# A change to a kernel

A Trainium2 kernel in raw Bass for eight cores. Each change is traced through the code before it is run; then its result is given, and at the end why.

## The inputs

From the reference program:

~~~python
kernel_name = 'mk_macaron_d1_jaxref_r8_21c69f'
_drawn_inputs = setup_inputs
def setup_inputs(seed: int=0):
    np.random.seed(seed)
    _w = jnp.asarray
    def _L0_attn_setup():
        import jax, jax.numpy as jnp
        import numpy as np
        HIDDEN = 256
        HEADS = 16
        HEAD_DIM = HIDDEN // HEADS
        key = jax.random.key(seed)
        kx, kq, kk, kv, ko = jax.random.split(key, 5)
        s = 1.0 / np.sqrt(HIDDEN)
        return {'x': jax.random.normal(kx, (2, 256, HIDDEN), dtype=jnp.float32), 'Wq': jax.random.normal(kq, (HIDDEN, HIDDEN), dtype=jnp.float32) * s, 'Wk': jax.random.normal(kk, (HIDDEN, HIDDEN), dtype=jnp.float32) * s, 'Wv': jax.random.normal(kv, (HIDDEN, HIDDEN), dtype=jnp.float32) * s, 'Wo': jax.random.normal(ko, (HIDDEN, HIDDEN), dtype=jnp.float32) * s}
    _L0_attn_in = _L0_attn_setup()
    def _L0_ffn_setup():
        import jax, jax.numpy as jnp
        import numpy as np
        HID = 256
        INTER = 1024
        NEXP = 8
        TOPK = 2
        EPS = 1e-05
        def _mock_fused_moe(x, selected_experts, routing_weights, expert_weight):
            y = jnp.einsum('bsh,hd->bsd', x, expert_weight)
            scale = routing_weights.sum(axis=-1, keepdims=True)
            return y * scale
        key = jax.random.key(seed)
        ks = jax.random.split(key, 6)
        s = lambda fan_in: 1.0 / np.sqrt(fan_in)
        return {'hidden_states': jax.random.normal(ks[0], (4, 512, HID), dtype=jnp.float32), 'gate_w': jax.random.uniform(ks[1], (HID, NEXP), jnp.float32, -s(HID), s(HID)), 'up_w': jax.random.uniform(ks[2], (HID, INTER), jnp.float32, -s(HID), s(HID)), 'down_w': jax.random.uniform(ks[3], (INTER, HID), jnp.float32, -s(INTER), s(INTER)), 'expert_weight': jax.random.normal(ks[4], (HID, HID), dtype=jnp.float32), 'ln_gamma': jnp.ones((HID,), jnp.float32), 'ln_beta': jnp.zeros((HID,), jnp.float32)}
    _L0_ffn_in = _L0_ffn_setup()
    _d = {'L0_attn_x': _L0_attn_in['x'], 'L0_attn_Wq': _L0_attn_in['Wq'], 'L0_attn_Wk': _L0_attn_in['Wk'], 'L0_attn_Wv': _L0_attn_in['Wv'], 'L0_attn_Wo': _L0_attn_in['Wo'], 'L0_ffn_gate_w': _L0_ffn_in['gate_w'], 'L0_ffn_up_w': _L0_ffn_in['up_w'], 'L0_ffn_down_w': _L0_ffn_in['down_w'], 'L0_ffn_expert_weight': _L0_ffn_in['expert_weight'], 'L0_ffn_ln_gamma': _L0_ffn_in['ln_gamma'], 'L0_ffn_ln_beta': _L0_ffn_in['ln_beta']}
    _x0 = _d['L0_attn_x']
    _d['L0_attn_x'] = jax.random.normal(jax.random.fold_in(jax.random.key(seed), 1), (1, 2048, 256), dtype=_x0.dtype)
    del _x0
    return _d
def setup_inputs(seed=0):
    import zlib
    import numpy as np
    out = dict(_drawn_inputs(seed))
    spreads = {'L0_ffn_ln_gamma': (1.0, 0.2), 'L0_ffn_ln_beta': (0.0, 0.1)}
    factors = {}
    for name, (base, spread) in spreads.items():
        noise = np.random.default_rng([zlib.crc32(name.encode()), seed]).standard_normal(out[name].shape)
        drawn = base * np.exp(spread * noise) if base else spread * noise
        out[name] = jnp.asarray(drawn.astype(out[name].dtype))
    for name, factor in factors.items():
        out[name] = (out[name] * factor).astype(out[name].dtype)
    return out
~~~

## The kernel

This version passes the check below. Parts that the changes do not touch are left out, as marked.

~~~python
from contextlib import ExitStack
from concourse import mybir
F32 = mybir.dt.float32
F32R = mybir.dt.float32r
BF16 = mybir.dt.bfloat16
ALU = mybir.AluOpType
ACT = mybir.ActivationFunctionType
AX = mybir.AxisListType
CORES = 8
P = 128
S = 2048
D = 256
I = 1024
E = 8
H = 16
DH = D // H
KC = D // P
IC = I // P
CH = 512
NC = S // CH
TC = CH // P
NT = S // P
OWN = S // CORES
OT = OWN // P
HALF = P * CORES
OTHERS = CORES - 1
TILES = HALF // P
HOME = {(0, 0): 0, (2, 0): 1}
G = 4
NG = H // G
YW = D + E
PARTS = 6 * DH
NSH = 3
NPR = 4
EPS = 1e-5
LOWEST = -3.0e38
SCALE = float(DH) ** -0.5
KB = 1024
OWNC = NC
TURN_AFTER = 3
TURN_B = 5
T1_AFTER = H + G + TURN_AFTER + 1
LAG = 3
def tiles_of(c):
    return TC if c < NC else OT
def first_query(t, kt):
    n = kt - TILES * t
    return 0 if n < 1 else P * (n - 1) // OTHERS // 2 * 2
def last_query(t, kt):
    n = kt - TILES * t
    return P if n < 1 else (P * n - 1) // OTHERS + 1
# ... lines 52 to 69 left out
        for at, g in turns:
# ... lines 71 to 74 left out
    def feed(rows, n, kind):
        while n > 0 and rows:
            step, t, *what = rows.pop(0)
            if step != "pause":
                add((kind, *what) if step == "max" else (step, t, *what))
            n -= step in ("max", "pause")
            while rows and rows[0][0] not in ("max", "pause"):
                add(rows.pop(0))
# ... lines 83 to 101 left out
    def statistics(kind, c):
        for j in range(tiles_of(c) if kind == "a" else TC):
            add(("stats", kind, c, j))
        add(("mean", kind, c))
    def normal_rows(kind, c):
        add(("root", kind, c))
        add(("rows", kind, c))
# ... lines 109 to 230 left out
ORDER, STEPS = make_order()
def numbered(*kinds):
    found = [e for e in ORDER if e[0] in kinds]
    return {e: n for n, e in enumerate(found)}
TURN = numbered("turn")
LN = {e[1:3]: n for e, n in numbered("mean").items()}
UP_RING = numbered("up", "k", "max0")
Y_RING = numbered("down", "v")
SHARED = {e: n for n, e in enumerate(e for e in ORDER if e[0] in ("q", "mturn", "accT", "attT", "proj")
                                     or e[0] == "turn" and e[3] == 0)}
MOE_RING = numbered("moe", "max0m", "s")
MAX0 = numbered("max0", "max0m")
MAX1 = numbered("max1")
MTURN = numbered("mturn")
GROUP_END = {(t, g): n + 1 for n, (t, g, kt) in enumerate(STEPS)}
def build(nc, x_in, need_col, need_row, wqT, wkT, wvT, woT, gate_w, up_w, down_w, expert_w, gamma, beta, out):
    def at(name, kb, shape, dt):
        return nc.alloc_sbuf_tensor_at(name, shape, dt, offset=16512 + int(kb * KB))
    with ExitStack() as ctx:
        def sem(name):
            return ctx.enter_context(nc.semaphore(name))
# ... lines 252 to 255 left out
        small = 6.5 * KB
        def tiny(name, shape, dt=F32):
            nonlocal small
            size = 4 if dt == F32 else 2
            for k in shape[1:]:
                size *= k
            t = at(name, small / KB, shape, dt)
            small += -(-size // 32) * 32
            return t
# ... lines 265 to 285 left out
        WU, WG = KC * I, KC * YW
        wall = at("wall", 7.9375, [P, 2 * (WU + WG)], F32R)
        wu = [wall[:, k * WU:(k + 1) * WU].rearrange("p (c n) -> p c n", c=KC) for k in range(2)]
        o = 2 * WU
        wg = [wall[:, o + k * WG:o + (k + 1) * WG].rearrange("p (c n) -> p c n", c=KC) for k in range(2)]
        wd = at("wd", 28.0625, [P, IC, D], F32)
        x = at("x", 44.0625, [P, 2, TC, D], F32)
        xn = at("xn", 52.0625, [P, TC, D], F32)
        xT = [[at(f"xT{b}{k}", 56.0625 + 8 * b + 4 * k, [P, KC, CH], F32R) for k in range(2)] for b in range(2)]
        hT = at("hT", 72.0625, [P, IC, CH], F32)
        K_late = [at(f"K{2 + k}", 72.0625 + 16 * k, [P, H, CH], BF16) for k in range(2)]
        relu = at("relu", 104.0625, [P, 2, CH], F32)
        pr = at("pr", 104.0625, [P, NPR, G, P], F32)
        moe = at("moe", 112.0625, [P, 2, D], F32)
        y = at("y", 114.0625, [P, 2, D], F32)
        yh = at("yh", 116.0625, [P, 2, D], F32)
        wp = [[at(f"wp{m}{k}", 118.0625 + 4 * m + 2 * k, [P, KC, D], F32R) for k in range(2)] for m in range(3)]
        parts = at("parts", 130.0625, [P, 2, 3, CH], BF16)
        rest = at("rest", 136.0625, [P, 2, CH], F32)
        K_early = [at(f"K{k}", 140.0625 + 16 * k, [P, H, CH], BF16) for k in range(2)]
# ... lines 306 to 309 left out
        V = at("V", 172.0625, [P, NT, H, DH + 1], F32)
        Q = at("Q", 189.0625, [P, OT, H, P], BF16)
        x_own = at("x_own", 197.0625, [P, OT, D], F32)
        ahead = at("ahead", 199.0625, [P, TILES, P], BF16)
        queries = at("queries", 201.0625, [P, P], F32)
        q_parts = at("q_parts", 202.0625, [P, 3, KC, P], BF16)
        q_rest = at("q_rest", 203.5625, [P, KC, P], F32)
        wo = at("wo", 52.0625, [P, KC, D], F32)
        sums = at("sums", 204.5625, [P, G, P], F32)
        att = at("att", 201.0625, [P, D], F32)
        attT = at("attT", 203.5625, [P, KC, P], F32)
        ident16 = at("ident16", 206.5625, [P, P], BF16)
        ones = at("ones", 204.5625, [NSH, CH], BF16)
        K = K_early + K_late
        ps = ctx.enter_context(nc.psum_tensor("ps", [P, 8, CH], F32))
        k_parts_d = nc.dram_tensor("k_parts_d", (NC, 3, D, CH), BF16).ap()
        q_parts_d = nc.dram_tensor("q_parts_d", (OT, 3, D, P), BF16).ap()
        tile_loaded = [sem(f"tile_loaded{k}") for k in range(TC)]
        x_loaded = [sem(f"x_loaded{c}") for c in range(NC)]
        wu_loaded, wu2_loaded, wd_loaded, wg_loaded = (sem(n) for n in ("wu_loaded", "wu2_loaded", "wd_loaded", "wg_loaded"))
        wp_loaded, wo_loaded, gb_loaded, need_loaded = (sem(n) for n in ("wp_loaded", "wo_loaded", "gb_loaded", "need_loaded"))
        consts_ready, iota_ready, masks_ready = sem("consts_ready"), sem("iota_ready"), sem("masks_ready")
        w_hi, w_lo, gb_ready, eps_ready, act_own = (sem(n) for n in ("w_hi", "w_lo", "gb_ready", "eps_ready", "act_own"))
        ones_ready, v_ones = sem("ones_ready"), sem("v_ones")
        dve, pool = sem("dve"), sem("pool")
        stats_done, mv_ready, sd_ready, xn_ready = (sem(n) for n in ("stats_done", "mv_ready", "sd_ready", "xn_ready"))
        turned, xT_hi, xT_lo = (sem(n) for n in ("turned", "xT_hi", "xT_lo"))
        up_done, relu_done, hid_done = (sem(n) for n in ("up_done", "relu_done", "hid_done"))
        moe_done, y_done, route_ready, moe_scaled, y_summed = (
            sem(n) for n in ("moe_done", "y_done", "route_ready", "moe_scaled", "y_summed"))
        mv2_ready, sd2_ready, yh_ready, x_beta, x_done = (sem(n) for n in ("mv2_ready", "sd2_ready", "yh_ready", "x_beta", "x_done"))
        out_stored = sem("out_stored")
        pj_done, part_h, rest_done, part_m, part_l = (sem(n) for n in ("pj_done", "part_h", "rest_done", "part_m", "part_l"))
        vj_done, v_done = sem("vj_done"), sem("v_done")
        parts_stored = sem("parts_stored")
        q_parts_stored = sem("q_parts_stored")
        k_stacked = [sem(f"k_stacked{c}") for c in range(NC)]
        ones_loaded = [sem(f"ones_loaded{c}") for c in range(NC)]
        q_done, q_part_h, q_rest_done, q_part_m, q_part_l = (
            sem(n) for n in ("q_done", "q_part_h", "q_rest_done", "q_part_m", "q_part_l"))
        q_stacked = [sem(f"q_stacked{t}") for t in range(OT)]
        max0_full, max0_free, max1_full, max1_free = (sem(n) for n in ("max0_full", "max0_free", "max1_full", "max1_free"))
        top_ready, m_parts_ready, top_turned, mrow_ready = (sem(n) for n in ("top_ready", "m_parts_ready", "top_turned", "mrow_ready"))
        acc_zeroed = sem("acc_zeroed")
        qk_done, exp_done, pv_done = (sem(n) for n in ("qk_done", "exp_done", "pv_done"))
        acc_out, acc_turned, att_ready, att_turned, attT_ready = (
            sem(n) for n in ("acc_out", "acc_turned", "att_ready", "att_turned", "attT_ready"))
        proj_done, x2_ready = sem("proj_done"), sem("x2_ready")
        def x_tile(c, j):
            if c == OWNC:
                return x_own[:, j]
            if (c, j) in HOME:
                return x_own[:, HOME[c, j]]
            return x[:, c % 2, j]
        def chunk_of(v):
            return min(v // TC, OWNC), v - TC * min(v // TC, OWNC)
        def width(c):
            return P * tiles_of(c)
        def hidden(c):
            return hT_own if c == OWNC else hT
        def diagonal(e):
            t, g, kt = STEPS[e]
            return kt >= CORES * t
        SPLIT_FFN = 3
        K_STACK = 16 * 3
        Q_STACK = 16 * 6
        SCORE = PARTS + NSH
# ... lines 377 to 392 left out
        def ring_of(event):
            return MOE_RING if event in MOE_RING else UP_RING
        def bank_of(event):
            return 6 + MOE_RING[event] % 2 if event in MOE_RING else 2 + UP_RING[event] % 2
        def ring_free(ring, event):
            n = ring[event]
            if n < 2:
                return None
            kind, *what = next(e for e, m in ring.items() if m == n - 2)
            if kind == "up":
                return relu_done, IC * what[0] + what[1] + 1
            if kind == "k":
                return rest_done, KC * what[0] + what[1] + 1
            if kind in ("max0", "max0m"):
                return max0_free, MAX0[(kind, *what)] + 1
            if kind == "moe":
                return moe_scaled, what[0] + 1
            if kind == "s":
                return exp_done, what[0] + 1
            if kind == "down":
                return y_summed, what[0] + 1
            return v_done, TC * what[0] + what[1] + 1
        block = ctx.enter_context(nc.Block())
        @block.sync
        def _(sp):
            def load_rows(c):
                first = 1 if (c, 0) in HOME else 0
                if first:
                    sp.dma_start(x_tile(c, 0), x_in[c * CH:c * CH + P, :]).then_inc(x_loaded[c], 16)
                sp.dma_start(x[:, c % 2, first:], x_in[c * CH + first * P:(c + 1) * CH, :].rearrange("(t p) d -> p t d", p=P)).then_inc(x_loaded[c], 16)
            for k in range(TC):
                sp.dma_start(x_tile(0, k), x_in[k * P:(k + 1) * P, :]).then_inc(tile_loaded[k], 16)
            half = I // 2
            for k, loaded in enumerate((wu_loaded, wu2_loaded)):
                sp.dma_start(raw_u[:, :, k * half:(k + 1) * half],
                             up_w.rearrange("(c p) n -> p c n", p=P)[:, :, k * half:(k + 1) * half]).then_inc(loaded, 16)
            sp.dma_start(raw_g[:, :, 0:D], expert_w.rearrange("(c p) n -> p c n", p=P)).then_inc(wg_loaded, 16)
            sp.dma_start(raw_g[:, :, D:YW], gate_w.rearrange("(c p) n -> p c n", p=P)).then_inc(wg_loaded, 16)
            sp.dma_start(wd[:], down_w.rearrange("(c p) n -> p c n", p=P)).then_inc(wd_loaded, 16)
            load_rows(1)
            sp.dma_start(gam[:], gamma.rearrange("(a d) -> a d", a=1).broadcast_to([P, D])).then_inc(gb_loaded, 16)
            sp.dma_start(bet[:], beta.rearrange("(a d) -> a d", a=1).broadcast_to([P, D])).then_inc(gb_loaded, 16)
            for m, w in enumerate((wqT, wkT, wvT)):
                sp.dma_start(raw_w[:, m], w.rearrange("(c p) n -> p c n", p=P)).then_inc(wp_loaded, 16)
            sp.dma_start(need[:], need_col).then_inc(need_loaded, 16)
            sp.dma_start(mask[:], need_row.rearrange("(a k) -> a k", a=1).broadcast_to([P, HALF])).then_inc(need_loaded, 16)
            def ones_rows(c):
                sp.wait_ge(ones_ready, 1)
                sp.dma_start(K[c][PARTS:SCORE], ones[:].rearrange("r (a s) -> r a s", a=1).broadcast_to([NSH, H, CH])).then_inc(ones_loaded[c], 16)
            for event in ORDER:
                kind, *what = event
                if kind == "rows" and what[0] == "b":
                    c = what[1]
                    if c + 2 < NC:
                        sp.wait_ge(xn_ready, LN[("b", c)] + 1)
                        load_rows(c + 2)
                elif kind == "k2":
                    c, w = what
                    if w == 0:
                        if c == 0:
                            sp.wait_ge(w_hi, SPLIT_FFN + 3)
                            sp.wait_ge(w_lo, SPLIT_FFN + 3)
                        if c >= 2:
                            sp.wait_ge(y_done, NT)
                        if c < 3:
                            ones_rows(c)
                        if c == 2:
                            ones_rows(3)
                    sp.wait_ge(part_l, KC * c + w + 1)
                    sp.dma_start(k_parts_d[c, :, w * P:(w + 1) * P].rearrange("a d s -> d a s"), parts[:, w]).then_inc(parts_stored, 16)
                elif kind == "stack":
                    c = what[0]
                    sp.wait_ge(parts_stored, 16 * KC * (c + 1))
                    r = 0
                    for n in (3, 2, 1):
                        sp.dma_start(K[c][r:r + n * DH].rearrange("r h s -> r (h s)"),
                                     k_parts_d[c, 0:n].rearrange("a (d h) s -> (a d) (h s)", h=H)).then_inc(k_stacked[c], 16)
# ... lines 470 to 484 left out
            for j in range(OT):
                sp.wait_ge(x_done, NT + j + 1)
                sp.dma_start(out[j * P:(j + 1) * P, :], x_own[:, j, :]).then_inc(out_stored, 16)
            sp.wait_ge(out_stored, 16 * OT)
        @block.gpsimd
        def _(gp):
            count = [0]
            def link(ins):
                count[0] += 1
                ins.then_inc(pool, 1)
                gp.wait_ge(pool, count[0])
            link(nc.gpsimd.memset(ident[:], 0.0))
            nc.gpsimd.affine_select(out=ident[:], in_=ident[:], compare_op=ALU.not_equal, fill=1.0, base=0,
                                    pattern=[[-1, P]], channel_multiplier=1).then_inc(consts_ready, 1)
            nc.gpsimd.iota(query_row[:], [[1, 1]], base=0, channel_multiplier=1,
                           allow_small_or_imprecise_dtypes=True).then_inc(iota_ready, 1)
            nc.gpsimd.iota(queries[:], [[1, P]], base=0, channel_multiplier=0,
                           allow_small_or_imprecise_dtypes=True).then_inc(iota_ready, 1)
            nc.gpsimd.memset(V[:, :, :, DH:DH + 1], 1.0).then_inc(v_ones, 1)
            def beta(v):
                c, j = chunk_of(v)
                gp.wait_ge(gb_ready, 2)
                gp.wait_ge(xn_ready, LN[("a", c)] + 1)
                nc.gpsimd.tensor_tensor(x_tile(c, j), x_tile(c, j), bet[:], ALU.add).then_inc(x_beta, 1)
            for event in ORDER:
                kind, *what = event
                if kind == "moe":
                    beta(what[0])
                elif kind == "k2":
                    n = KC * what[0] + what[1]
                    gp.wait_ge(part_m, n + 1)
                    nc.gpsimd.tensor_tensor(parts[:, n % 2, 2], rest[:, n % 2], parts[:, n % 2, 1], ALU.subtract).then_inc(part_l, 1)
                elif kind == "q2":
                    gp.wait_ge(q_part_m, what[0] + 1)
                    nc.gpsimd.tensor_tensor(q_parts[:, 2], q_rest[:], q_parts[:, 1], ALU.subtract).then_inc(q_part_l, 1)
                elif kind == "top":
                    t, g = what
                    n = NG * t + g
                    gp.wait_ge(top_ready, n + 1)
                    if n:
                        gp.wait_ge(top_turned, n)
                    link(nc.gpsimd.tensor_scalar(mneg[:], mcol[:, t, G * g:G * g + G], -1.0, None, ALU.mult))
                    link(nc.gpsimd.tensor_copy(m_parts[:, 0], mneg[:]))
                    link(nc.gpsimd.tensor_tensor(mrest[:], mneg[:], m_parts[:, 0], ALU.subtract))
                    link(nc.gpsimd.tensor_copy(m_parts[:, 1], mrest[:]))
                    nc.gpsimd.tensor_tensor(m_parts[:, 2], mrest[:], m_parts[:, 1], ALU.subtract).then_inc(m_parts_ready, 1)
        @block.scalar
        def _(act):
            def weight_hi(dst, src, loaded, n):
                act.wait_ge(loaded, n)
                nc.scalar.copy(dst, src).then_inc(w_hi, 1)
            def square(c, u):
                act.wait_ge(relu_done, u + 1)
                if u % IC == 0 and c:
                    act.wait_ge(y_done, TC * c)
                nc.scalar.activation(hidden(c)[:, u % IC], relu[:, u % 2, 0:width(c)], ACT.Square).then_inc(hid_done, 1)
            def root(ln, n):
                act.wait_ge(mv_ready, ln + 1)
                nc.scalar.activation(sd[:, 0:n], mv[:, 0:n, 1], ACT.Sqrt, bias=eps_t[:, 0:1]).then_inc(sd_ready, 1)
            def turned_hi(event):
                c, h = event[2:]
                n = TURN[event]
                act.wait_ge(turned, n + 1)
                nc.scalar.copy(xT[c % 2][0][:, :, OWN * h:OWN * h + OWN], ps[:, event[3], :].rearrange("p (k n) -> p k n", k=KC)).then_inc(xT_hi, 1)
            act.wait_ge(eps_ready, 1)
            nc.scalar.activation(scratch[:], eps_t[:], ACT.Sqrt).then_inc(act_own, 1)
            for event in ORDER:
# ... lines 552 to 566 left out
                elif kind == "up":
                    c, i = what
                    u = IC * c + i
                    if c == 0 and i == 2:
                        weight_hi(wg[0], raw_g[:], wg_loaded, 32)
                    act.wait_ge(up_done, u + 1)
                    if u >= 2:
                        act.wait_ge(hid_done, u - 1)
                    if c == OWNC and i == 0:
                        act.wait_ge(pv_done, len(STEPS))
                    nc.scalar.activation(relu[:, u % 2, 0:width(c)], ps[:, bank_of(event), 0:width(c)], ACT.Relu).then_inc(relu_done, 1)
                    if i:
                        square(c, u - 1)
                    if i == IC - 1:
                        square(c, u)
                elif kind == "moe":
                    v = what[0]
                    act.wait_ge(route_ready, v + 1)
                    if v >= 2:
                        act.wait_ge(y_summed, v - 1)
                    nc.scalar.mul(moe[:, v % 2], ps[:, bank_of(event), 0:D], route[:, v % 2:v % 2 + 1]).then_inc(moe_scaled, 1)
                elif kind == "root2":
                    v = what[0]
                    act.wait_ge(mv2_ready, v + 1)
                    nc.scalar.activation(sd2[:, v % 2:v % 2 + 1], mv2[:, v % 2, 1:2], ACT.Sqrt, bias=eps_t[:, 0:1]).then_inc(sd2_ready, 1)
                elif kind == "k":
                    c, w = what
                    n = KC * c + w
                    act.wait_ge(pj_done, n + 1)
                    if c:
                        act.wait_ge(parts_stored, 16 * KC * c)
                    nc.scalar.copy(parts[:, n % 2, 0], ps[:, bank_of(event), :]).then_inc(part_h, 1)
                elif kind == "k2":
                    n = KC * what[0] + what[1]
                    act.wait_ge(rest_done, n + 1)
                    nc.scalar.copy(parts[:, n % 2, 1], rest[:, n % 2]).then_inc(part_m, 1)
                elif kind == "v":
                    c, j = what
                    t = TC * c + j
                    act.wait_ge(vj_done, t + 1)
                    if t == 0:
                        act.wait_ge(v_ones, 1)
                    nc.scalar.copy(V[:, t, :, 0:DH], ps[:, 4 + Y_RING[event] % 2, 0:D].rearrange("p (h d) -> p h d", h=H)).then_inc(v_done, 1)
                elif kind == "q":
                    t = what[0]
                    act.wait_ge(q_done, t + 1)
                    if t:
                        act.wait_ge(q_parts_stored, 16 * KC * t)
                    nc.scalar.copy(q_parts[:, 0], ps[:, 0, 0:KC * P].rearrange("p (k n) -> p k n", k=KC)).then_inc(q_part_h, 1)
                elif kind == "q2":
                    act.wait_ge(q_rest_done, what[0] + 1)
                    nc.scalar.copy(q_parts[:, 1], q_rest[:]).then_inc(q_part_m, 1)
                elif kind == "s":
                    e = what[0]
                    t, g, kt = STEPS[e]
                    q0 = first_query(t, kt)
                    act.wait_ge(qk_done, e + 1)
                    if e == 0:
                        act.wait_ge(hid_done, IC * NC)
                    if e >= NPR:
                        act.wait_ge(pv_done, e - NPR + 1)
                    nc.scalar.activation(pr[:, e % NPR, :, q0:P], ps[:, bank_of(event), :].rearrange("p (j q) -> p j q", j=G)[:, :, q0:P],
                                         ACT.Exp, scale=SCALE).then_inc(exp_done, 1)
                elif kind == "acc":
                    t, g = what
                    act.wait_ge(pv_done, GROUP_END[(t, g)])
                    if (t, g) == (0, 0):
                        for loaded in ones_loaded:
                            act.wait_ge(loaded, 16)
                    if t:
                        act.wait_ge(acc_turned, NG * (t - 1) + g + 1)
                    nc.scalar.copy(sums[:, g], ps[:, 1, g * P:(g + 1) * P]).then_inc(acc_out, 1)
                elif kind == "attT":
                    t = what[0]
                    act.wait_ge(att_turned, t + 1)
                    if t:
                        act.wait_ge(proj_done, t)
                    nc.scalar.copy(attT[:], ps[:, 0, 0:KC * P].rearrange("p (k n) -> p k n", k=KC)).then_inc(attT_ready, 1)
        @block.vector
        def _(v_):
            count = [0]
            def link(ins):
                count[0] += 1
                ins.then_inc(dve, 1)
                v_.wait_ge(dve, count[0])
            def weight_lo(dst, src, hi, n):
                v_.wait_ge(w_hi, n)
                nc.vector.tensor_tensor(dst, src, hi.bitcast(F32), ALU.subtract).then_inc(w_lo, 1)
            stats_count = [0]
            def ln_stats(part, c, j):
                if part == "b":
                    v_.wait_ge(x_done, TC * c + j + 1)
                elif c == OWNC:
                    v_.wait_ge(x2_ready, j + 1)
                elif c == 0:
                    v_.wait_ge(tile_loaded[j], 16)
                else:
                    v_.wait_ge(x_loaded[c], 32 if (c, 0) in HOME else 16)
                stats_count[0] += 1
                nc.vector.bn_stats(stat[:, j], x_tile(c, j)).then_inc(stats_done, 1)
            def ln_mean(part, c):
                v_.wait_ge(stats_done, stats_count[0])
                for j in range(tiles_of(c)):
                    last = nc.vector.bn_aggr(mv[:, j], stat[:, j])
                last.then_inc(mv_ready, 1)
            def ln_rows(part, c):
                ln = LN[(part, c)]
                v_.wait_ge(sd_ready, ln + 1)
                n = tiles_of(c)
                link(nc.vector.reciprocal(rs[:, 0:n], sd[:, 0:n]))
                if ln:
                    v_.wait_ge(turned, 2 * ln)
                if c == OWNC:
                    v_.wait_ge(proj_done, OT)
                for j in range(n):
                    last = nc.vector.tensor_scalar(xn[:, j], x_tile(c, j), mv[:, j, 0:1], rs[:, j:j + 1], ALU.subtract, ALU.mult)
                last.then_inc(xn_ready, 1)
            def turned_lo(event):
                c, h = event[2:]
                v_.wait_ge(xT_hi, TURN[event] + 1)
                n = slice(OWN * h, OWN * h + OWN)
                nc.vector.tensor_tensor(xT[c % 2][1][:, :, n], ps[:, event[3], :].rearrange("p (k n) -> p k n", k=KC),
                                        xT[c % 2][0][:, :, n].bitcast(F32), ALU.subtract).then_inc(xT_lo, 1)
            def masked_max(scores, first, w, dst):
                return nc.vector.tensor_tensor_reduce(scores, scores, mask[:, first:first + w], 1.0, LOWEST, ALU.add, ALU.max, dst)
            nc.vector.memset(eps_t[:], EPS).then_inc(eps_ready, 1)
            for event in ORDER:
                kind, *what = event
                if kind == "split":
                    cols = slice(what[0] * I // 2, (what[0] + 1) * I // 2)
                    weight_lo(wu[1][:, :, cols], raw_u[:, :, cols], wu[0][:, :, cols], what[0] + 1)
                    if what[0]:
                        nc.vector.memset(ones[:], 1.0).then_inc(ones_ready, 1)
                elif kind == "split_qkv":
                    m = what[0] - 1
                    weight_lo(wp[m][1][:], raw_w[:, m], wp[m][0][:], SPLIT_FFN + 1 + m)
                elif kind == "stats":
                    ln_stats(*what)
                elif kind == "mean":
                    ln_mean(*what)
                elif kind == "rows":
                    ln_rows(*what)
                elif kind == "turn":
                    turned_lo(event)
                elif kind == "up":
# ... lines 712 to 719 left out
                    if c == 0 and i == 5:
                        v_.wait_ge(need_loaded, 32)
                        v_.wait_ge(iota_ready, 2)
                        nc.vector.tensor_scalar(mask[:], mask[:], query_row[:, 0:1], LOWEST, ALU.is_gt, ALU.mult).then_inc(masks_ready, 1)
                        for n in range(TILES):
# ... lines 725 to 734 left out
                elif kind == "down":
                    v = what[0]
                    k = v % 2
                    v_.wait_ge(moe_scaled, v + 1)
                    v_.wait_ge(y_done, v + 1)
                    nc.vector.tensor_tensor(y[:, k], ps[:, 4 + Y_RING[event] % 2, 0:D], moe[:, k], ALU.add).then_inc(y_summed, 1)
                    v_.wait_ge(y_summed, v + 1)
# ... lines 742 to 748 left out
                elif kind == "norm":
# ... lines 750 to 754 left out
                    v_.wait_ge(yh_ready, v + 1)
                    v_.wait_ge(x_beta, v + 1)
                    xt = x_tile(c, j)
                    nc.vector.scalar_tensor_tensor(xt, yh[:, k], rs2[:, k:k + 1], xt, ALU.mult, ALU.add).then_inc(x_done, 1)
                elif kind == "k":
                    n = KC * what[0] + what[1]
                    v_.wait_ge(part_h, n + 1)
                    if n >= 2:
                        v_.wait_ge(part_l, n - 1)
                    nc.vector.tensor_tensor(rest[:, n % 2], ps[:, bank_of(event), :], parts[:, n % 2, 0], ALU.subtract).then_inc(rest_done, 1)
                elif kind == "q":
                    t = what[0]
# ... lines 767 to 771 left out
                elif kind in ("max0", "max0m"):
                    h, s = what
                    v_.wait_ge(max0_full, MAX0[event] + 1)
                    if MAX0[event] == 0:
                        v_.wait_ge(masks_ready, 2 + TILES)
                    masked_max(ps[:, bank_of(event), :], CH * s, CH, mxp[:, 0, h, s:s + 1]).then_inc(max0_free, 1)
                elif kind == "max1":
                    h, s = what
# ... lines 780 to 793 left out
                elif kind == "mturn":
                    t, g = what
                    v_.wait_ge(top_turned, MTURN[event] + 1)
                    nc.vector.tensor_copy(Q[PARTS:SCORE, t, G * g:G * g + G, :],
                                          ps[PARTS:SCORE, 0, :].rearrange("p (j q) -> p j q", j=G)).then_inc(mrow_ready, 1)
                elif kind == "zero":
                    v_.wait_ge(xT_lo, TURN[("turn", "b", NC - 1, 1)] + 1)
                    nc.vector.memset(ps[:, 1, :], 0.0).then_inc(acc_zeroed, 1)
                elif kind == "accT":
# ... lines 803 to 809 left out
                    nc.vector.tensor_tensor(att[:, G * DH * g:G * DH * (g + 1)].rearrange("p (j d) -> p j d", j=G), heads[:, :, 0:DH],
                                            inv[:].rearrange("p (j a) -> p j a", a=1).broadcast_to([P, G, DH]), ALU.mult).then_inc(att_ready, 1)
                elif kind == "proj":
                    t = what[0]
# ... lines 814 to 817 left out
        def _(pe):
            def wait(what):
                if what:
                    pe.wait_ge(*what)
            def turn(event):
                part, c, h = event[1:]
                pe.wait_ge(xn_ready, LN[(part, c)] + 1)
                bank = event[3]
                if bank == 0:
                    wait(shared_free(event))
                elif TURN[event] > 1:
                    pe.wait_ge(xT_lo, TURN[event] - 1)
                for j in range(OT):
                    for k in range(KC):
                        mm = nc.tensor.transpose(ps[:, bank, k * OWN + P * j:k * OWN + P * j + P], xn[:, OT * h + j, P * k:P * k + P], ident[:])
                mm.then_inc(turned, 1)
            def product(dst, lhs, rhs, chunks):
                n = 0
                for k in chunks:
                    for a, b in ((0, 0), (0, 1), (1, 0)):
                        mm = nc.tensor.matmul(dst, lhs(a, k), rhs(b, k), start=(n == 0), stop=(n == 3 * len(chunks) - 1))
                        n += 1
                return mm
            def turned_rows(c):
                n = TURN[("turn", "a", c, tiles_of(c) // OT - 1)] + 1
                pe.wait_ge(xT_hi, n)
                pe.wait_ge(xT_lo, n)
            def normed_rows(c):
                n = TURN[("turn", "b", c, 1)] + 1
                pe.wait_ge(xT_hi, n)
                pe.wait_ge(xT_lo, n)
            pe.wait_ge(consts_ready, 1)
            for event in ORDER:
# ... lines 851 to 856 left out
                elif kind == "up":
# ... lines 858 to 861 left out
                    if c == 0 and i % 4 == 0:
                        pe.wait_ge(w_hi, 1 + i // 4)
                        pe.wait_ge(w_lo, 1 + i // 4)
                    if c == OWNC and i < 2:
                        pe.wait_ge(max1_free, len(MAX1))
# ... lines 867 to 870 left out
                elif kind == "moe":
# ... lines 872 to 874 left out
                    if v == 0:
                        pe.wait_ge(w_hi, 3)
                        pe.wait_ge(w_lo, 3)
                    wait(ring_free(MOE_RING, event))
                    product(ps[:, bank_of(event), 0:YW], lambda a, k: xt[a][:, k, P * j:P * j + P], lambda b, k: wg[b][:, k, :],
                            range(KC)).then_inc(moe_done, 1)
                elif kind in ("down0", "down"):
# ... lines 882 to 894 left out
                    if kind == "down":
                        mm.then_inc(y_done, 1)
                elif kind == "k":
                    c, w = what
                    if w == 0:
                        normed_rows(c)
                    if (c, w) == (0, 0):
                        pe.wait_ge(w_hi, SPLIT_FFN + 3)
                        pe.wait_ge(w_lo, SPLIT_FFN + 3)
                    wait(ring_free(UP_RING, event))
                    xt = xT[c % 2]
# ... lines 906 to 913 left out
                elif kind == "q":
# ... lines 915 to 917 left out
                    if t == 0:
                        pe.wait_ge(w_hi, SPLIT_FFN + 3)
                        pe.wait_ge(w_lo, SPLIT_FFN + 3)
                    wait(shared_free(event))
                    xt = xT[c % 2]
                    for w in range(KC):
                        mm = product(ps[:, 0, P * w:P * w + P], lambda a, k: wp[0][a][:, k, P * w:P * w + P],
                                     lambda b, k: xt[b][:, k, 0:P], range(KC))
                    mm.then_inc(q_done, 1)
                elif kind in ("max0", "max0m"):
                    h, s = what
                    if MAX0[event] == 0:
                        pe.wait_ge(q_stacked[0], Q_STACK)
                    if h == 0:
                        pe.wait_ge(k_stacked[s], K_STACK)
                    wait(ring_free(ring_of(event), event))
                    nc.tensor.matmul(ps[:, bank_of(event), :], Q[0:PARTS, 0, h, :], K[s][0:PARTS, h, :], start=True, stop=True).then_inc(max0_full, 1)
                elif kind == "max1":
                    h, s = what
                    n = MAX1[event]
                    if n == 0:
                        pe.wait_ge(q_stacked[1], Q_STACK)
                        pe.wait_ge(rest_done, KC * NC)
                        pe.wait_ge(max0_free, len(MAX0))
                        pe.wait_ge(v_done, NT)
                    if (h, s) == (0, 1):
                        for c in (2, 3):
                            pe.wait_ge(k_stacked[c], K_STACK)
                    if n >= 2:
                        pe.wait_ge(max1_free, n - 1)
                    for c in range(2):
                        mm = nc.tensor.matmul(ps[:, 2 + 2 * (n % 2) + c, :], Q[0:PARTS, 1, h, :], K[2 * s + c][0:PARTS, h, :], start=True, stop=True)
                    mm.then_inc(max1_full, 1)
                elif kind == "mturn":
                    t, g = what
                    pe.wait_ge(m_parts_ready, MTURN[event] + 1)
                    if MTURN[event] == 0:
                        pe.wait_ge(masks_ready, 2 + TILES)
                    wait(shared_free(event))
                    for j in range(G):
                        mm = nc.tensor.matmul(ps[PARTS:SCORE, 0, j * P:j * P + P], m_parts[:, :, j], ident16[:], start=True, stop=True)
                    mm.then_inc(top_turned, 1)
                elif kind == "s":
                    e = what[0]
                    t, g, kt = STEPS[e]
                    if kt == 0:
                        pe.wait_ge(mrow_ready, NG * t + g + 1)
                    if g == 0 and kt % TC == 0:
                        pe.wait_ge(ones_loaded[kt // TC], 16)
                    wait(ring_free(MOE_RING, event))
                    q0 = first_query(t, kt)
                    if diagonal(e):
                        q1 = last_query(t, kt)
                        band = ps[:, bank_of(event), :].rearrange("p (j q) -> p j q", j=G)[:, :, q0:q1]
                        late = ahead[:, kt - TILES * t, q0:q1].rearrange("p (a q) -> p a q", a=1)
                        nc.tensor.matmul(band, ident16[:], late.broadcast_to([P, G, q1 - q0]), start=True, stop=False,
                                         skip_group_check=True)
                    for j in range(G):
                        h = G * g + j
                        mm = nc.tensor.matmul(ps[:, bank_of(event), j * P + q0:j * P + P],
                                              K[kt // TC][0:SCORE, h, P * (kt % TC):P * (kt % TC) + P], Q[0:SCORE, t, h, q0:P], start=not diagonal(e), stop=True,
                                              skip_group_check=diagonal(e))
                    mm.then_inc(qk_done, 1)
                elif kind == "pv":
                    e = what[0]
                    t, g, kt = STEPS[e]
                    q0 = first_query(t, kt)
                    pe.wait_ge(exp_done, e + 1)
                    if e == 0:
                        pe.wait_ge(acc_zeroed, 1)
                    if kt == 0 and NG * t + g:
                        pe.wait_ge(acc_out, NG * t + g)
                    for j in range(G):
                        mm = nc.tensor.matmul(ps[32 * j:32 * j + DH + 1, 1, P * g + q0:P * g + P], V[:, kt, G * g + j, :], pr[:, e % NPR, j, q0:P],
                                              start=(kt == 0), stop=(kt == CORES * (t + 1) - 1))
                    mm.then_inc(pv_done, 1)
                elif kind == "accT":
                    t, g = what
                    pe.wait_ge(acc_out, NG * t + g + 1)
                    wait(shared_free(event))
                    nc.tensor.transpose(ps[:, 0, 0:P], sums[:, g], ident[:]).then_inc(acc_turned, 1)
                elif kind == "attT":
                    t = what[0]
                    pe.wait_ge(att_ready, NG * (t + 1))
                    wait(shared_free(event))
                    for k in range(KC):
                        mm = nc.tensor.transpose(ps[:, 0, P * k:P * k + P], att[:, P * k:P * k + P], ident[:])
                    mm.then_inc(att_turned, 1)
                elif kind == "proj":
                    t = what[0]
# ... lines 1008 to 1010 left out
                    for k in range(KC):
                        mm = nc.tensor.matmul(ps[:, 0, 0:D], attT[:, k, :], wo[:, k, :], start=(k == 0), stop=(k == KC - 1))
                    mm.then_inc(proj_done, 1)
def kernel(L0_attn_x, L0_attn_Wq, L0_attn_Wk, L0_attn_Wv, L0_attn_Wo, L0_ffn_gate_w, L0_ffn_up_w, L0_ffn_down_w,
           L0_ffn_expert_weight, L0_ffn_ln_gamma, L0_ffn_ln_beta):
# ... lines 1016 to 1018 left out
    def by_width(w):
        return np.ascontiguousarray(w.reshape(D, H, DH).transpose(0, 2, 1).reshape(D, D))
# ... lines 1021 to 1038 left out
        rows = own[:P] + others[:first] + own[P:] + others[first:]
# ... lines 1040 to 1044 left out
    args = [nc.dram_tensor(f"in_{n}", a.shape, mybir.dt.from_np(a.dtype), kind="ExternalInput").ap() for n, a in ins[0].items()]
    res = nc.dram_tensor("res", (OWN, D), F32, kind="ExternalOutput").ap()
# ... lines 1047 to 1050 left out
~~~

## The check

Each version is built for the chip and then run in the instruction-level simulator with its race detector on. The run must end, and the outputs must be finite and agree with the reference within bounds. A version can fail by a data race, a semaphore race, a deadlock, NaN or inf, wrong values, a read of memory that it has not written, or a refusal by the build. The simulator fills memory that was never written with NaN and refuses most reads of bytes that still belong to an earlier tile.

## Change 1, to the kernel above

~~~diff
--- before.py
+++ after.py
@@ -293,7 +293,7 @@
         xn = at("xn", 52.0625, [P, TC, D], F32)
         xT = [[at(f"xT{b}{k}", 56.0625 + 8 * b + 4 * k, [P, KC, CH], F32R) for k in range(2)] for b in range(2)]
         hT = at("hT", 72.0625, [P, IC, CH], F32)
-        K_late = [at(f"K{2 + k}", 72.0625 + 16 * k, [P, H, CH], BF16) for k in range(2)]
+        K_late = [at(f"K{2 + k}", 88.0625 - 16 * k, [P, H, CH], BF16) for k in range(2)]
         relu = at("relu", 104.0625, [P, 2, CH], F32)
         pr = at("pr", 104.0625, [P, NPR, G, P], F32)
         moe = at("moe", 112.0625, [P, 2, D], F32)
@@ -319,7 +319,6 @@
         att = at("att", 201.0625, [P, D], F32)
         attT = at("attT", 203.5625, [P, KC, P], F32)
         ident16 = at("ident16", 206.5625, [P, P], BF16)
-        ones = at("ones", 204.5625, [NSH, CH], BF16)
         K = K_early + K_late
         ps = ctx.enter_context(nc.psum_tensor("ps", [P, 8, CH], F32))
         k_parts_d = nc.dram_tensor("k_parts_d", (NC, 3, D, CH), BF16).ap()
@@ -330,7 +329,7 @@
         wp_loaded, wo_loaded, gb_loaded, need_loaded = (sem(n) for n in ("wp_loaded", "wo_loaded", "gb_loaded", "need_loaded"))
         consts_ready, iota_ready, masks_ready = sem("consts_ready"), sem("iota_ready"), sem("masks_ready")
         w_hi, w_lo, gb_ready, eps_ready, act_own = (sem(n) for n in ("w_hi", "w_lo", "gb_ready", "eps_ready", "act_own"))
-        ones_ready, v_ones = sem("ones_ready"), sem("v_ones")
+        ones_ready, q_cleared, v_ones = sem("ones_ready"), sem("q_cleared"), sem("v_ones")
         dve, pool = sem("dve"), sem("pool")
         stats_done, mv_ready, sd_ready, xn_ready = (sem(n) for n in ("stats_done", "mv_ready", "sd_ready", "xn_ready"))
         turned, xT_hi, xT_lo = (sem(n) for n in ("turned", "xT_hi", "xT_lo"))
@@ -344,7 +343,6 @@
         parts_stored = sem("parts_stored")
         q_parts_stored = sem("q_parts_stored")
         k_stacked = [sem(f"k_stacked{c}") for c in range(NC)]
-        ones_loaded = [sem(f"ones_loaded{c}") for c in range(NC)]
         q_done, q_part_h, q_rest_done, q_part_m, q_part_l = (
             sem(n) for n in ("q_done", "q_part_h", "q_rest_done", "q_part_m", "q_part_l"))
         q_stacked = [sem(f"q_stacked{t}") for t in range(OT)]
@@ -436,9 +434,6 @@
                 sp.dma_start(raw_w[:, m], w.rearrange("(c p) n -> p c n", p=P)).then_inc(wp_loaded, 16)
             sp.dma_start(need[:], need_col).then_inc(need_loaded, 16)
             sp.dma_start(mask[:], need_row.rearrange("(a k) -> a k", a=1).broadcast_to([P, HALF])).then_inc(need_loaded, 16)
-            def ones_rows(c):
-                sp.wait_ge(ones_ready, 1)
-                sp.dma_start(K[c][PARTS:SCORE], ones[:].rearrange("r (a s) -> r a s", a=1).broadcast_to([NSH, H, CH])).then_inc(ones_loaded[c], 16)
             for event in ORDER:
                 kind, *what = event
                 if kind == "rows" and what[0] == "b":
@@ -452,12 +447,8 @@
                         if c == 0:
                             sp.wait_ge(w_hi, SPLIT_FFN + 3)
                             sp.wait_ge(w_lo, SPLIT_FFN + 3)
-                        if c >= 2:
+                        if c == 3:
                             sp.wait_ge(y_done, NT)
-                        if c < 3:
-                            ones_rows(c)
-                        if c == 2:
-                            ones_rows(3)
                     sp.wait_ge(part_l, KC * c + w + 1)
                     sp.dma_start(k_parts_d[c, :, w * P:(w + 1) * P].rearrange("a d s -> d a s"), parts[:, w]).then_inc(parts_stored, 16)
                 elif kind == "stack":
@@ -500,7 +491,14 @@
                            allow_small_or_imprecise_dtypes=True).then_inc(iota_ready, 1)
             nc.gpsimd.iota(queries[:], [[1, P]], base=0, channel_multiplier=0,
                            allow_small_or_imprecise_dtypes=True).then_inc(iota_ready, 1)
+            gp.wait_ge(iota_ready, 2)
+            nc.gpsimd.memset(Q[PARTS:].rearrange("r t h q -> r (t h q)").bitcast(mybir.dt.uint32), 0).then_inc(q_cleared, 1)
+            gp.wait_ge(q_cleared, 1)
             nc.gpsimd.memset(V[:, :, :, DH:DH + 1], 1.0).then_inc(v_ones, 1)
+            def ones_rows(c):
+                rows = K[c][PARTS:].rearrange("r h s -> r (h s)").bitcast(mybir.dt.uint32)
+                nc.gpsimd.memset(rows, 0x3F803F80).then_inc(ones_ready, 1)
+                gp.wait_ge(ones_ready, c + 1)
             def beta(v):
                 c, j = chunk_of(v)
                 gp.wait_ge(gb_ready, 2)
@@ -514,6 +512,18 @@
                     n = KC * what[0] + what[1]
                     gp.wait_ge(part_m, n + 1)
                     nc.gpsimd.tensor_tensor(parts[:, n % 2, 2], rest[:, n % 2], parts[:, n % 2, 1], ALU.subtract).then_inc(part_l, 1)
+                elif kind == "v" and what[0] == 0 and what[1]:
+                    gp.wait_ge(w_hi, SPLIT_FFN + 3)
+                    gp.wait_ge(w_lo, SPLIT_FFN + 3)
+                    gp.wait_ge(part_l, KC)
+                    ones_rows(what[1] - 1)
+                elif kind == "k" and what == [NC - 2, 0]:
+                    gp.wait_ge(y_done, NT)
+                    gp.wait_ge(x_beta, NT)
+                    tops = sum(e[0] == "top" for e in ORDER[:ORDER.index(event)])
+                    if tops:
+                        gp.wait_ge(m_parts_ready, tops)
+                    ones_rows(NC - 1)
                 elif kind == "q2":
                     gp.wait_ge(q_part_m, what[0] + 1)
                     nc.gpsimd.tensor_tensor(q_parts[:, 2], q_rest[:], q_parts[:, 1], ALU.subtract).then_inc(q_part_l, 1)
@@ -631,8 +641,7 @@
                     t, g = what
                     act.wait_ge(pv_done, GROUP_END[(t, g)])
                     if (t, g) == (0, 0):
-                        for loaded in ones_loaded:
-                            act.wait_ge(loaded, 16)
+                        act.wait_ge(ones_ready, NC)
                     if t:
                         act.wait_ge(acc_turned, NG * (t - 1) + g + 1)
                     nc.scalar.copy(sums[:, g], ps[:, 1, g * P:(g + 1) * P]).then_inc(acc_out, 1)
@@ -695,8 +704,6 @@
                 if kind == "split":
                     cols = slice(what[0] * I // 2, (what[0] + 1) * I // 2)
                     weight_lo(wu[1][:, :, cols], raw_u[:, :, cols], wu[0][:, :, cols], what[0] + 1)
-                    if what[0]:
-                        nc.vector.memset(ones[:], 1.0).then_inc(ones_ready, 1)
                 elif kind == "split_qkv":
                     m = what[0] - 1
                     weight_lo(wp[m][1][:], raw_w[:, m], wp[m][0][:], SPLIT_FFN + 1 + m)
@@ -928,10 +935,12 @@
                     h, s = what
                     if MAX0[event] == 0:
                         pe.wait_ge(q_stacked[0], Q_STACK)
+                        pe.wait_ge(q_cleared, 1)
                     if h == 0:
                         pe.wait_ge(k_stacked[s], K_STACK)
+                        pe.wait_ge(ones_ready, s + 1)
                     wait(ring_free(ring_of(event), event))
-                    nc.tensor.matmul(ps[:, bank_of(event), :], Q[0:PARTS, 0, h, :], K[s][0:PARTS, h, :], start=True, stop=True).then_inc(max0_full, 1)
+                    nc.tensor.matmul(ps[:, bank_of(event), :], Q[:, 0, h, :], K[s][:, h, :], start=True, stop=True).then_inc(max0_full, 1)
                 elif kind == "max1":
                     h, s = what
                     n = MAX1[event]
@@ -943,10 +952,11 @@
                     if (h, s) == (0, 1):
                         for c in (2, 3):
                             pe.wait_ge(k_stacked[c], K_STACK)
+                            pe.wait_ge(ones_ready, c + 1)
                     if n >= 2:
                         pe.wait_ge(max1_free, n - 1)
                     for c in range(2):
-                        mm = nc.tensor.matmul(ps[:, 2 + 2 * (n % 2) + c, :], Q[0:PARTS, 1, h, :], K[2 * s + c][0:PARTS, h, :], start=True, stop=True)
+                        mm = nc.tensor.matmul(ps[:, 2 + 2 * (n % 2) + c, :], Q[:, 1, h, :], K[2 * s + c][:, h, :], start=True, stop=True)
                     mm.then_inc(max1_full, 1)
                 elif kind == "mturn":
                     t, g = what
@@ -963,7 +973,7 @@
                     if kt == 0:
                         pe.wait_ge(mrow_ready, NG * t + g + 1)
                     if g == 0 and kt % TC == 0:
-                        pe.wait_ge(ones_loaded[kt // TC], 16)
+                        pe.wait_ge(ones_ready, kt // TC + 1)
                     wait(ring_free(MOE_RING, event))
                     q0 = first_query(t, kt)
                     if diagonal(e):
@@ -975,7 +985,7 @@
                     for j in range(G):
                         h = G * g + j
                         mm = nc.tensor.matmul(ps[:, bank_of(event), j * P + q0:j * P + P],
-                                              K[kt // TC][0:SCORE, h, P * (kt % TC):P * (kt % TC) + P], Q[0:SCORE, t, h, q0:P], start=not diagonal(e), stop=True,
+                                              K[kt // TC][:, h, P * (kt % TC):P * (kt % TC) + P], Q[:, t, h, q0:P], start=not diagonal(e), stop=True,
                                               skip_group_check=diagonal(e))
                     mm.then_inc(qk_done, 1)
                 elif kind == "pv":
~~~

### Trace

**1. Diff, hunk by hunk.**
- `K_late`: K2 moves to 88.0625 KB and K3 to 72.0625 KB, a swap.
- The `ones` tile, `ones_loaded[c]` and the sync `ones_rows` DMAs go. `q_cleared` is new. `ones_ready` now counts 1 to 4.
- Sync `k2`: the `y_done` wait moves from c >= 2 to c == 3.
- Gpsimd: memset of `Q[PARTS:]` at the start, and memsets of `K[c][PARTS:]` at v(0,1..3) and k(2,0).
- Scalar `acc`: waits `ones_ready` NC. Vector: the `ones` memset goes.
- Tensor: max0, max1 and s read all 128 partitions of Q and K, with new waits.

**2. The swap.** `hT` is 8*512*4 = 16384 B at 72.0625 to 88.0625. K2 is 16*512*2 = 16384 B at 88.0625 to 104.0625, ending where `relu` and `pr` begin. K3 takes exactly hT's bytes. No printed tile other than K2 lies in 88 to 104. Lines 306 to 309 (the `raw_*` tiles and `hT_own`) are not printed. Question: may K2 be written before `y_done` NT? Its first writers are the memset at v(0,3), behind `w_hi` and `w_lo` 6, and the stack(2) DMAs, issued after the sync queue's own `w_hi`/`w_lo` wait at k2(0,0). Six counts are two wu halves, wg and three projections, so every raw weight tile has been read by then. `hT_own` is first written in the OWNC phase, after the scores. On the printed lines K2 is free.

**3. K3 over hT.** The sync queue waits `sp.wait_ge(y_done, NT)` at k2(3,0), ahead of both stores of chunk 3. Stack(3) then waits `parts_stored` 16*2*4 = 128. The stack DMAs therefore come after the last down matmul has read hT. The gpsimd memset of rows 96 to 127 has its own `gp.wait_ge(y_done, NT)`. Scalar's hT writes precede the downs through `hid_done`. Closed by those two waits.

**4. Removed waits.** Sync loses `ones_ready` 1 and the early `y_done`. The latter guarded K2 on hT, which no longer overlap. Scalar's four `ones_loaded` waits kept `sums` (204.5625) off `ones` at the same address, and that tile is gone. Tensor's per-chunk wait becomes `ones_ready >= kt // TC + 1`. No lost wait protects a remaining access.

**5. Memset values.** K rows: [32, 16*512] bf16 become 4096 uint32 words of 0x3F803F80, and each half 0x3F80 is bf16 1.0. Could an fp32 immediate round this? The highest set bit is 29 and the lowest is 7, a span of 23 bits, which fits fp32's 24. It is exact by either route. The Q clear covers 2*16*128 bf16 = 2048 words of zero. Byte offsets such as 16512 + 90176 are multiples of 4, and the merged dims are contiguous. Start partition 96 with 32 partitions is SBUF only, legal for this engine. Whether the size-changing `bitcast` is accepted on a rearranged pattern is not shown; a free dim of even length is its natural form.

**6. Never-written bytes under the 128-row matmul.** Q rows 0 to 95 come from `q_stacked`, rows 96 to 127 from the clear, waited by `pe.wait_ge(q_cleared, 1)` at the first max0. K rows 0 to 95 come from `k_stacked[s]`, rows 96 to 127 from `ones_ready >= s + 1`. For max1, chunks 0 and 1 were waited by max0 on the same queue, and chunks 2 and 3 by `ones_ready >= c + 1` at (0,1). The clear covers both t. All 128 rows are written before the first read.

**7. Do the extra rows change a value?** In max0 and max1, Q rows 96 to 127 must still be zero. `mturn` puts minus the maximum into rows 96 to 98 of (t, heads of group g). It needs `top(t,g)`, which rests on the masked maxima of that group's heads, themselves after max0 or max1 of those heads. Other heads occupy other columns. So each maximum adds 0*1. In s, rows 96 to 98 add the maximum parts times one as before, and rows 99 to 127 add zero. This also orders the vector write after the clear and after the tensor reads, through `max0_full`/`max1_full` and `top_turned`. The maxima section is partly left out.

**8. Early Q clear against another tile.** Q spans 189.0625 to 197.0625. V ends at 172.0625 + 16*16*17*4/1024 = 189.0625, and `x_own` begins at 197.0625. The raw tiles' addresses are unprinted. The old sync wait on `w_hi` and `w_lo` before writing K0 points to the raw tiles lying in K's bytes, though that is an inference. No printed tile overlaps Q.

**9. Early ones.** For K0 and K1 the gpsimd waits `w_hi` 6 and `w_lo` 6 before the memset, matching the old guard. At v(0,1), (0,2), (0,3), `what[1] - 1` is 0, 1, 2 and the waits inside `ones_rows` are 1, 2, 3; at k(2,0) c is 3 and the wait is 4. The increments are one engine's, each waited before the next, so no threshold can be met by the wrong one.

**10. Can gpsimd block itself?** `gp.wait_ge(part_l, KC)` needs its own k2(0,0) and k2(0,1) earlier in ORDER than v(0,1). `gp.wait_ge(x_beta, NT)` needs 16 moe events before k(2,0). ORDER's construction (lines 109 to 230) is not printed, so neither can be settled. `tops` is counted from ORDER itself, so that wait cannot exceed what was issued. `what` is a list, so `what == [NC - 2, 0]` matches.

**11. Cross-engine cycle at k(2,0).** Gpsimd waits `y_done` 16. Could a down of chunk 3 need later gpsimd work? Downs need hid_done and `y_summed`; norms need `x_beta`, already 16 if step 10 holds. Vector k for n = 4 and 5 needs `part_l` 3 and 4, from chunk 1. Only n = 6, in chunk 3, needs `part_l` 5. A top placed between k(2,0) and the last down could stall tensor's mturn, but that position is unseen. No printed cycle appears.

**12. Neighbours on gpsimd.** The Trainium skill's GPSIMD page states that consecutive Pool instructions are not a barrier between Q7 cores. The Q clear and each K memset are followed by a wait on their own completion and share no bytes with the adjacent instructions. Consumers use the semaphores, so nothing relies on Pool program order.

**13. Weighing.** No fault follows from printed lines. The riskiest new access is the K3 memset over hT, closed by `gp.wait_ge(y_done, NT)`; the new full-height reads are closed by `q_cleared` and `ones_ready`. The residual risk is a gpsimd self-wait if ORDER differs from what the constants assume, then an unseen overlay. The forecast is a pass.

Verdict before the run: it passes the check (chance of passing: 79 in 100).

### Result

The version passed the check. It also gave the right result on a Trainium2 chip.

## Why change 1 passed

A near version failed with a data race:

~~~text
RaceCondition: Serialization hazard (Pool instruction with Q7 core 6 writing SBUF partitions 96-111 then Pool instruction with Q7 core 0 writing SBUF partitions 96-111): the earlier instruction is Pool instruction #9 and engine Pool is only synchronized with Pool instructions through #5 when the current instruction issues; two Q7 cores both reading, or both writing, the same 16 SBUF partitions at the same time can corrupt data and hang the Pool engine (seen on trn2 hardware). Make the Pool engine wait for the earlier instruction's completion before it issues the current one.
Earlier instruction:
[cut]
~~~

From that version to this one:

~~~diff
--- before.py
+++ after.py
@@ -492,9 +492,12 @@
             nc.gpsimd.iota(queries[:], [[1, P]], base=0, channel_multiplier=0,
                            allow_small_or_imprecise_dtypes=True).then_inc(iota_ready, 1)
+            gp.wait_ge(iota_ready, 2)
             nc.gpsimd.memset(Q[PARTS:].rearrange("r t h q -> r (t h q)").bitcast(mybir.dt.uint32), 0).then_inc(q_cleared, 1)
+            gp.wait_ge(q_cleared, 1)
             nc.gpsimd.memset(V[:, :, :, DH:DH + 1], 1.0).then_inc(v_ones, 1)
             def ones_rows(c):
                 rows = K[c][PARTS:].rearrange("r h s -> r (h s)").bitcast(mybir.dt.uint32)
                 nc.gpsimd.memset(rows, 0x3F803F80).then_inc(ones_ready, 1)
+                gp.wait_ge(ones_ready, c + 1)
             def beta(v):
                 c, j = chunk_of(v)
@@ -513,7 +516,12 @@
                     gp.wait_ge(w_hi, SPLIT_FFN + 3)
                     gp.wait_ge(w_lo, SPLIT_FFN + 3)
+                    gp.wait_ge(part_l, KC)
                     ones_rows(what[1] - 1)
                 elif kind == "k" and what == [NC - 2, 0]:
                     gp.wait_ge(y_done, NT)
+                    gp.wait_ge(x_beta, NT)
+                    tops = sum(e[0] == "top" for e in ORDER[:ORDER.index(event)])
+                    if tops:
+                        gp.wait_ge(m_parts_ready, tops)
                     ones_rows(NC - 1)
                 elif kind == "q2":
~~~

The easiest place to break is a Pool write that starts at partition 96 next to full-height Pool writes. The Q7 cores are counted from the operand's start partition, so in `nc.gpsimd.memset(Q[PARTS:]...)` core 0 writes partitions 96-111. In a full-height instruction, core 6 does. By the message's rule, two cores writing the same 16 partitions at once is a hazard, and the bytes need not coincide.

In the near version Pool was synchronized only through #5 when #9 clashed with a start-96 write. The message as printed, with its end cut, does not name the pair. Likely #9 is the `queries` iota and the later one the Q clear, since the only earlier wait is the `link` on the `ident` memset.

Here `gp.wait_ge(iota_ready, 2)` completes both iotas before the clear, and `gp.wait_ge(q_cleared, 1)` completes the clear before the full-height `V` memset. The K rows get the same fence. Before them stand `gp.wait_ge(part_l, KC)`, or for the last chunk `x_beta` at NT plus `m_parts_ready` at `tops`; after them stands `gp.wait_ge(ones_ready, c + 1)`. The simulator accepted these fences. The near version's fault on a chip is not run here; the message reports the hazard as seen on trn2.

The trace in hindsight. Step 12 reached the right place and noted the trailing waits, but its reason is not enough: it says the memsets "share no bytes with the adjacent instructions", "so nothing relies on Pool program order". Shared partitions under different cores suffice, so the waits on both sides are what protect the writes. It omitted the leading waits' role.

Steps 2, 7, 8, 10 and 11 rested partly on left-out lines. The passing run settles for this program the gpsimd self-wait, the possible cycle, the `bitcast`, and any overlay fault visible to the check. The recounted numbers (0x3F803F80 spanning 23 bits, 128 for `parts_stored`, V ending at 189.0625) hold.

To carry over. When a Pool instruction starting at a nonzero partition is added among full-height Pool instructions, count the Q7 cores from its start partition and check that Pool waits for completion on both sides, even where no byte is shared.
